# A change to a kernel

A Trainium2 kernel in raw Bass. Each change is traced through the code before it is run; then its result is given, and at the end why.

## The inputs

The reference program's inputs, by name, type and shape:

~~~text
x: float32 [8192, 64]
adj: float32 [8192, 8192]
L0_gnn_W: float32 [2, 128, 64]
L1_gnn_weight: float32 [64, 64]
L1_gnn_bias: float32 [64]
L2_gnn_u: float32 [8192, 64]
L3_gnn_W: float32 [64, 128]
~~~

## The kernel

This version passes the check below. Parts that the changes do not touch are left out, as marked.

~~~python
import concourse.bass as bass
from concourse import mybir
from contextlib import ExitStack
N = 8192
F = 64
P = 128
BLOCK = 512
NB = N // BLOCK
TPB = BLOCK // P
SQUARE = 32
QUARTERS = P // SQUARE
SQUARES = BLOCK // SQUARE
HALF = BLOCK // 2
NT = N // P
SWEEPS = 5
GROUP = 4
NGROUPS = NT // GROUP
X_LOADS = ((0, 0, 4), (1, 4, 8), (3, 8, 16))
SLOT = TPB * BLOCK
SHARED = 5
RING = 8
SLOTS = SHARED + RING
TURN = (14, 15)
FILL_UP = {2: (6, 7, 8, 9, 10, 11, 12, 13), 4: (7, 8, 9, 10, 11, 12, 13)}
FILLS = {2: (1, 1, 3, 1, 1, 1), 4: (3, 1, 2, 1, 0, 0)}
FILL_DOWN = (1, 3, 4, 5, 6, 2, 7, 8, 9)
REUSED_WITHIN = 12
RETAINED = ((NB - 1, NB - 4), (NB - 1, NB - 3), (NB - 1, NB - 2), (NB - 1, NB - 1), (NB - 2, NB - 2))
FILL_LAST = tuple((NB - 1, j) for j in range(NB - 5, NB))
DEGREES_AT = {11: (12, 16), 7: (8, 12), 3: (4, 8), 0: (1, 4)}
DEGREES_LAST = (0, 1)
DEGREE_AFTER = 5
TURNS_AT = {4: (5,), 3: (4, 9), 2: (4, 9), 1: (4, 9), 0: (7, 10, 13)}
ASIDE_ABOVE = {11: 2, 10: 3}
ASIDE_DIAGONAL = NB - 3
DIAGONAL_IN = {3: NB - 1, 4: NB - 2, 5: NB - 3}
FOLDED_LATER = {14: (14, 15), 13: (11, 12, 13)}
SHARE = 1.0
TOGETHER = 2
READY_AT = 4
SEVEN_SWEEPS = (2, 3)
SEVENS_OVER = 5
PLAIN_FIRST = 1
SEVENS_BEFORE_PLAIN = 2
PLAIN_END = {(2, 0): 2, (3, NB - 1): 2}
SUMS = 3
EPS = 1e-5
P_DROP = 0.1
WITH_OWN_OPERAND = (1, 2, 5)
FIRST_CONSTS = 2
LATER_CONSTS = 6
CONSTS_AT = 3
class Row:
    def __init__(self, r):
        self.r = r
        self.sweep = r // NB + 1
        at = r % NB
        upwards = self.sweep in (2, 4, 5)
        self.i = i = NB - 1 - at if upwards else at
        self.half = (self.sweep - 1) % 2
        self.own = self.sweep in WITH_OWN_OPERAND
        self.single = {1: [*range(i + 1, NB), i], 3: [] if i else [i], 5: [*range(i, -1, -1)]}.get(self.sweep, [])
        self.double = {1: [*range(max(0, i - 2), i)], 2: [*range(NB - 1, i, -1)], 3: [*range(i)], 4: [*range(NB - 1, i, -1)]}\
            .get(self.sweep, [])
        self.sevens = []
        if self.sweep in SEVEN_SWEEPS and len(self.double) > SEVENS_OVER:
            first, end = PLAIN_FIRST, len(self.double) - PLAIN_END.get((self.sweep, i), 1)
            between = first + SEVENS_BEFORE_PLAIN
            self.sevens = [j for n, j in enumerate(self.double) if first <= n < end and n != between]
ROWS = [Row(r) for r in range(SWEEPS * NB)]
ROW_OF = {(row.sweep, row.i): row for row in ROWS}
class Block:
    def __init__(self, number, row, j, kind, first, last):
        self.number, self.row, self.j, self.kind, self.first, self.last = number, row, j, kind, first, last
        self.seven = kind == "double" and j in row.sevens
def make_plan():
    plan, count = [], [0]
    def extend(steps):
        for step in steps:
            if callable(step):
                step()
            else:
                plan.append(step)
    def blocks(row, js, kind, at=None):
        for n, j in enumerate(js):
            extend((at or {}).get(n, []))
            whole = {"single": row.single, "double": row.double}.get(kind, js)
            plan.append(("block", Block(count[0], row, j, kind, j == whole[0], j == whole[-1])))
            count[0] += 1
        extend((at or {}).get(len(js), []))
    def late(sweep, i, js, taken=True):
        blocks(ROW_OF[sweep, i], js, "late")
        taking = ("added", plan[-1][1])
        if taken:
            plan.append(taking)
        return taking
    def early(i, js):
        blocks(ROW_OF[1, i], js, "early")
        plan.append(("added_both", plan[-1][1]))
    def row_of(row, post_at, hoisted=False, between=None):
        n_single = 0 if hoisted else len(row.single)
        total = n_single + len(row.double)
        before = [("post", ROWS[row.r - 1])] if row.r % NB or row.sweep == SWEEPS else []
        if row.double:
            post_at = min(post_at, total - 1)
        at = {n: [] for n in range(total + 1)}
        if n_single == 0:
            at[0].append(("first", row))
        if row.own:
            at[min(1, n_single)].append(("turn", row))
        at[min(post_at, total)] += before
        for n in range(1, total + 1):
            at[n] += between(row.i, n) if between else []
        if row.sweep == 4 and row.i in DEGREES_AT:
            at[min(DEGREE_AFTER, total)].append(("degree", row))
        if row.sweep == 2 and row.i not in FILL_UP[2] or row.sweep == 3 and row.i not in (0, *FILL_DOWN, *DIAGONAL_IN.values()):
            at[PLAIN_FIRST + SEVENS_BEFORE_PLAIN if row.sevens else 1].append(lambda: late(row.sweep, row.i, [row.i]))
        if row.sweep == 3 and row.i in DIAGONAL_IN:
            at[1].append(lambda: late(3, DIAGONAL_IN[row.i], [DIAGONAL_IN[row.i]]))
        if n_single:
            at[n_single].insert(0, ("first", row))
# ... lines 122 to 126 left out
        else:
            blocks(row, row.single, "single", at)
    def upwards(sweep, between=None):
        bottom, before = ROW_OF[sweep, NB - 1], ROW_OF[sweep - 1, NB - 1]
        fill = [*FILL_UP[sweep]]
        fills = FILLS[sweep]
        def fill_with(n, taken=True):
            takings = []
            for _ in range(n):
                i = fill.pop()
                takings.append(late(sweep, i, [i], taken))
            return takings
# ... lines 139 to 175 left out
    def downwards(row):
        if row.sweep == 3 and row.i >= 1 and row.i - 1 not in FILL_UP[4] and row.i - 1 not in TURN:
            late(4, row.i - 1, [row.i - 1])
    for row in ROWS[:NB]:
# ... lines 180 to 199 left out
    first, second, third = ROWS[2 * NB: 2 * NB + 3]
# ... lines 201 to 222 left out
    for row in ROWS[2 * NB + 3: 3 * NB]:
# ... lines 224 to 228 left out
    def of_sweep_5(i, n):
        done = i + 1 if n >= READY_AT else i + 2
        def some():
            due[0] += 1 / SHARE
            ready = {k: [j for j in js if j >= done and (k, j) not in FILL_LAST] for k, js in open_blocks.items()}
            while due[0] >= TOGETHER and any(ready.values()):
                k = max(ready, key=lambda k: (min(len(ready[k]), TOGETHER), max([0, *ready[k]]), k))
                js = ready.pop(k)[:TOGETHER]
                due[0] -= len(js)
                open_blocks[k] = [j for j in open_blocks[k] if j not in js]
                late(SWEEPS, k, js)
        def own():
            known = [low for at, (low, _) in DEGREES_AT.items() if at > i or at == i and n > DEGREE_AFTER]
            if known and n in TURNS_AT[min(i, 4)] and unturned and unturned[0].i >= max(done, min(known)):
                plan.append(("turn", unturned.pop(0)))
        return [some, own]
    upwards(4, of_sweep_5)
    unposted = [ROWS[4 * NB - 1]]
    for row in ROWS[4 * NB:]:
        row.single = open_blocks[row.i]
        steps = []
        if row.i == NB - 1 or row.i == NB - 2 or row.i % 2:
            steps = [("post", of) for of in unposted]
            unposted = []
        unposted.append(row)
        if len(row.single) == 1:
            blocks(row, row.single, "single")
            plan.append(("first", row))
            plan.extend(steps)
        else:
            blocks(row, row.single, "single", {1: steps})
            plan.append(("first", row))
        if row.i == 15:
            plan.append(("close_upper", row))
        if row.i == 14:
            plan.append(("degree", row))
        if row.i == 13:
            plan.extend(("scale", of) for of in unturned)
        if row.i == 9:
            plan.extend(("turn", of) for of in unturned)
        if row.i == 5:
            plan.extend(("turn_rest", of) for of in unturned)
    for row in unposted:
        plan.append(("post", row))
    return plan
def with_sevens(plan):
    every = [b for what, b in plan if what == "block" and b.seven]
    columns = {(b.row.sweep, b.j) for b in every}
    of_row = {row.r: [b for b in every if b.row is row] for row in ROWS if row.sevens}
    steps, made = [], set()
    def sums7(following):
        for b in following:
            if b not in made:
                made.add(b)
                steps.append(("sums7", b))
    for what, of in plan:
        steps.append((what, of))
        if what == "post" and of.sweep == 2 and of.i in FOLDED_LATER:
            steps.append(("close_below", of))
        if what == "post" and (of.sweep, of.i) in columns:
            steps.append(("combine", of))
        elif what == "block" and of.seven:
            n, mine = every.index(of), of_row[of.row.r]
            if of is mine[-1]:
                steps.extend([("mix", of.row), ("mixed", of.row)])
            else:
                sums7(b for b in every[n + SUMS:n + SUMS + 1] if b.row is of.row)
                if of is mine[-2]:
                    sums7(of_row.get(of.row.r + 1, [])[:1])
        elif what == "doubles":
            sums7(of_row.get(of.r + 1, [])[:SUMS])
    return steps
def used(row, kind, plan):
    return next(b.number for what, b in plan if what == "block" and b.row is row and b.kind == kind and b.last) + 1
PLAN = with_sevens(make_plan())
BLOCKS = [block for what, block in PLAN if what == "block"]
ADDED = [last for what, last in PLAN if what in ("added", "added_both")]
def sums_in(b):
    i, j = b.row.i, b.j
    aside = j >= NB - ASIDE_ABOVE.get(i, 0) if j > i else i == j >= ASIDE_DIAGONAL
    if j > i:
        return "above" if b.kind == "double" and b.row.sweep == 4 and not aside \
            else "aside" if b.kind == "double" and b.row.sweep == 2 and aside else None
    if aside:
        return "aside" if b.kind == "late" and b.row.sweep == 3 else None
    return "below" if b.row.sweep == 1 and b.kind != "late" else None
PARTS = ("below", "above", "aside")
DEGREE_BLOCKS = [b for b in BLOCKS if sums_in(b)]
DEGREE_OF = {(part, i): [b for b in DEGREE_BLOCKS if b.row.i == i and sums_in(b) == part] for part in PARTS for i in range(NB)}
LATER_ROWS = [i for rows in FOLDED_LATER.values() for i in rows]
DEGREE_GROUPS = [*DEGREES_AT.values(), DEGREES_LAST]
def folded_at_once(part, i):
    return not (part == "below" and i in LATER_ROWS or part == "above" and i == 0)
def make_folds():
    folds = []
    for what, of in PLAN:
        if what == "block" and of in DEGREE_BLOCKS:
            part = sums_in(of)
            if of is DEGREE_OF[part, of.row.i][-1] and folded_at_once(part, of.row.i):
                folds.append((part, of.row.i))
        elif what == "close_below":
            folds.extend(("below", i) for i in FOLDED_LATER[of.i])
        elif what == "close_upper":
            folds.append(("above", 0))
    return folds
FOLDS = make_folds()
def folded_with(rows):
    return max(n + 1 for n, (_, i) in enumerate(FOLDS) if rows[0] <= i < rows[1])
def degree_group(row):
    if row.sweep == SWEEPS:
        return len(DEGREE_GROUPS) - 1
    return [*DEGREES_AT].index(row.i)
class Load:
    def __init__(self, first):
        self.uses, self.slot, self.turn = [first], None, None
def make_loads():
    loads, of, latest = [], [], {}
    for b in BLOCKS:
        at = b.row.i, b.j
# ... lines 348 to 356 left out
def place_loads(loads):
    opened = max(b.number for b in BLOCKS if b.seven)
    free = {slot: -1 if slot >= SHARED else opened for slot in range(SLOTS)}
    turns = {slot: 0 for slot in range(SLOTS)}
    for load in loads:
        first = load.uses[0].number
        slot = min((slot for slot in free if free[slot] < first), key=lambda slot: (free[slot], slot))
        load.slot, load.turn = slot, turns[slot]
        turns[slot] += 1
        free[slot] = load.uses[-1].number
LOADS, LOAD_OF = make_loads()
place_loads(LOADS)
SHIFTED = [row for row in ROWS if row.sweep in (2, 4)]
SEVEN_ROWS = [row for row in ROWS if row.sevens]
SEVEN_BLOCKS = [b for b in BLOCKS if b.seven]
COMBINED = [(row.sweep, row.i) for what, row in PLAN if what == "combine"]
def sums_place(sweep, j):
    return sorted({j for s, j in COMBINED if s == sweep}, reverse=sweep == SEVEN_SWEEPS[0]).index(j)
def rows_with_doubles(r):
    return sum(bool(row.double) for row in ROWS[: r + 1])
def rows_with_first(r):
    return sum(bool(row.single or not row.double) for row in ROWS[: r + 1])
def turned_by_tensor(row):
    return row.sweep == 2 and row.i == NB - 1
def closed_by_tensor(row):
    return row.sweep != 4 or row.i > NB - 4
def posts(r):
    return sum(closed_by_tensor(row) for row in ROWS[: r + 1])
def rows_turned_back(r):
    return sum(not closed_by_tensor(row) for row in ROWS[: r + 1])
def rows_with_own(r):
    return sum(turned_by_tensor(row) for row in ROWS[: r + 1])
def rows_in_squares(r):
    return sum(row.own and not turned_by_tensor(row) for row in ROWS[: r + 1])
def added_to(row):
    return max([n + 1 for n, last in enumerate(ADDED) if last.row is row], default=0)
SPARE = [("spare", 0), ("spare", 1)]
SINGLE = [("single_acc", 0), ("single_acc", 1)]
IDLE_FOR = 24
def make_places():
    singles = {bank: [] for bank in SINGLE}
    for n, (what, of) in enumerate(PLAN):
# ... lines 399 to 404 left out
    place_of, before, last, first = {}, {}, {}, None
    for n, (what, of) in enumerate(PLAN):
# ... lines 407 to 416 left out
        elif what == "turn" and turned_by_tensor(of) or what == "degree":
# ... lines 418 to 433 left out
        before[key] = [last[bank][1]] if bank in last else []
        last[bank] = (n, use)
    return place_of, before
PLACE_OF, USED_BEFORE = make_places()
def make_begun():
    begun, fresh, held_over, count = set(), set(), {}, 0
    for what, of in PLAN:
        if what in ("added", "added_both"):
# ... lines 442 to 453 left out
FRESH, HELD_OVER = make_begun()
def gnn_kernel(nc, adj, x, w_both, w_own, bias, u, identity, ones, out):
    f32 = mybir.dt.float32
    ALU = mybir.AluOpType
    ACT = mybir.ActivationFunctionType
    ctx = ExitStack()
    with ctx:
        def sb(name, shape):
            return ctx.enter_context(nc.sbuf_tensor(name, shape, f32))
        def bank(name):
            return ctx.enter_context(nc.psum_tensor(name, [P, BLOCK], f32))
        def sem(name):
            return ctx.enter_context(nc.semaphore(name))
# ... lines 467 to 471 left out
        store = sb("store", [P, SLOTS * SLOT])
# ... lines 473 to 482 left out
        deg_part = sb("deg_part", [P, 2 * BLOCK])
# ... lines 484 to 499 left out
        def bank_of(key):
            name, n = PLACE_OF[key]
            return banks[name][n]
        mixing = scaled[:, :, :, :].rearrange("p s t f -> p (s t f)")
        def inside(at, *dims):
            base = store[:, at:at + 1]
            return bass.AP(base.tensor, base.offset, [base.ap[0], *([step, count] for step, count in dims), [1, HALF]])
        def sums_at(b):
            n = SEVEN_BLOCKS.index(b) % SUMS
            return n * 3 * BLOCK
        def block_sums(b):
            at = sums_at(b)
            return inside(at, (BLOCK, 2)), inside(at + HALF, (BLOCK, 2)), inside(at + 2 * BLOCK, (HALF, 2))
        def operand_sums(sweep, j):
            at = SUMS * 3 * BLOCK + sums_place(sweep, j) * 4 * 2 * F
            return [store[:, at + n * 2 * F:at + (n + 1) * 2 * F].rearrange("p (t f) -> p t f", t=2) for n in range(4)]
        def below(i):
            return store[:, i * BLOCK:(i + 1) * BLOCK]
        loaded = [sem(f"loaded{i}") for i in range(SLOTS)]
        x_loaded = [sem(f"x_loaded{i}") for i in range(len(X_LOADS))]
        first_consts = sem("first_consts")
        later_consts = sem("later_consts")
        u_loaded = [sem(f"u_loaded{i}") for i in range(2)]
        out_stored = [sem(f"out_stored{i}") for i in range(2)]
        eps_set = sem("eps_set")
        blocks_used = sem("blocks_used")
        turned = sem("turned")
        posted = sem("posted")
# ... lines 528 to 536 left out
        step = sem("step")
# ... lines 538 to 543 left out
        deg_taken = sem("deg_taken")
        var_ready = sem("var_ready")
        first_ready = sem("first_ready")
        norm_ready = sem("norm_ready")
        partial_saved = sem("partial_saved")
        own_ready = sem("own_ready")
        own_scaled = sem("own_scaled")
        squares_ready = sem("squares_ready")
        tanh_ready = sem("tanh_ready")
        sd_ready = sem("sd_ready")
        operand_combined = sem("operand_combined")
        sums_made = sem("sums_made")
        first_product_saved = sem("first_product_saved")
        mix_done = sem("mix_done")
        sevens_taken = sem("sevens_taken")
        other_saved = sem("other_saved")
        sevens_added = sem("sevens_added")
        shift_ready = sem("shift_ready")
        weights_cleared = sem("weights_cleared")
        def data_of(b):
            at = LOAD_OF[b.number].slot * SLOT
            return store[:, at:at + SLOT]
        def wait_loaded(wait_ge, b):
            load = LOAD_OF[b.number]
            wait_ge(loaded[load.slot], 16 * (load.turn + 1))
        def wait_saved(wait_ge, r):
            first = rows_with_doubles(min(r, NB - 1))
            if r < NB and first:
                wait_ge(partial_added, first)
            sevens = sum(row.r <= r for row in SEVEN_ROWS)
            if r >= NB and rows_with_doubles(r) > first + sevens:
                wait_ge(partial_saved, rows_with_doubles(r) - first - sevens)
            if sevens:
                wait_ge(sevens_added, sevens)
        def wait_partial(wait_ge, row):
            if row.sweep == 1:
                return
            before = ROW_OF[row.sweep - 1, row.i]
            if before.double:
                wait_saved(wait_ge, before.r)
        def wait_operand(wait_ge, sweep, j):
            if sweep == 1:
                wait_ge(first_ready, j * TPB // GROUP + 1)
            elif sweep == 2:
                wait_ge(tanh_ready, ROW_OF[1, j].r + 1)
            else:
                wait_ge(norm_ready, ROW_OF[sweep - 1, j].r + 1 - NB)
        def tiles(i):
            return slice(i * TPB, (i + 1) * TPB)
        def half_of(half):
            return slice(half * F, (half + 1) * F)
        def nodes_of(half):
            return slice(half * HALF, (half + 1) * HALF)
        block = ctx.enter_context(nc.Block())
        @block.sync
        def _(sp):
            last_in = {}
            for n, load in enumerate(LOADS):
                b = load.uses[0]
                for piece, (at, first, end) in enumerate(X_LOADS):
                    if at == n:
                        cut = slice(first * GROUP, end * GROUP)
                        sp.dma_start(resid[:, cut, :], x[:, cut, :]).then_inc(x_loaded[piece], 16)
                old = last_in.get(load.slot)
                if old:
                    sp.wait_ge(blocks_used, old.uses[-1].number + 1)
                    for use in old.uses:
                        if use in DEGREE_BLOCKS:
                            sp.wait_ge(deg_added, DEGREE_BLOCKS.index(use) + 1)
                elif load.slot < SHARED:
                    sp.wait_ge(blocks_used, SEVEN_BLOCKS[-1].number + 1)
                last_in[load.slot] = load
                sp.dma_start(store[:, load.slot * SLOT:(load.slot + 1) * SLOT], adj[b.row.i, b.j])\
                    .then_inc(loaded[load.slot], 16)
        @block.gpsimd
        def _(pool):
            pool.memset(w_stack[:, 2:4, :], 0.0).then_inc(weights_cleared, 1)
            pool.memset(deg_quarter[:, :], 0.0).then_inc(deg_cleared, 1)
            for row in ROWS:
                if row.sweep == 3:
                    pool.wait_ge(norm_ready, row.r - 1 - NB)
                    pool.dma_start(u_in[:, row.r % 2], u[:, tiles(row.i), :]).then_inc(u_loaded[row.r % 2], 16)
        @block.tensor
        def _(pe):
            waited = {}
            def wait_new(semaphore, value):
                if waited.get(semaphore.name, 0) < value:
                    waited[semaphore.name] = value
                    pe.wait_ge(semaphore, value)
            def tiles_of(b):
                return data_of(b).rearrange("p (t i) -> p t i", t=TPB)
            def one_product(b, acc):
                stream = tiles_of(b)
                for t in range(TPB):
                    for h in range(2):
                        last = nc.tensor.matmul(
                            acc[half_of(h), 0:HALF], operand[:, b.j * TPB + t, half_of(b.row.half)],
                            stream[:, t, nodes_of(h)], start=b.first and t == 0, stop=b.last and t == TPB - 1)
                return last
            def single(b):
                if b.first:
                    wait_place(("single", b.row.r))
                return one_product(b, single_acc[b.row.r % 2])
            def wait_place(key):
                for what, of in USED_BEFORE[key]:
                    if what == "added":
                        wait_new(added_taken, ADDED.index(of) + 1)
                    elif what == "turn":
                        wait_new(own_ready, rows_with_own(of.r))
                    elif what == "single":
                        wait_new(first_taken, rows_with_first(of.r))
                    elif what == "seven":
                        wait_new(sevens_taken, SEVEN_ROWS.index(of) + 1)
                    else:
                        wait_new(deg_taken, degree_group(of) + 1)
            def two_products(b, acc):
                stream = tiles_of(b)
                for t in range(TPB):
                    for half in range(2):
                        last = nc.tensor.matmul(
                            acc[half_of(half), :], operand[:, b.j * TPB + t, half_of(half)], stream[:, t, :],
                            start=b.first and t == 0, stop=b.last and t == TPB - 1)
                return last
            def seven_products(b):
                wait_new(operand_combined, COMBINED.index((b.row.sweep, b.j)) + 1)
                if b.j == b.row.sevens[0]:
                    wait_place(("seven", b.row.r))
                wait_new(sums_made, SEVEN_BLOCKS.index(b) + 1)
                first_two, last_two = slice(b.j * TPB, b.j * TPB + 2), slice(b.j * TPB + 2, b.j * TPB + 4)
                mine, other = b.row.half, 1 - b.row.half
# ... lines 674 to 690 left out
            def double(b):
                if b.seven:
                    return seven_products(b)
                if b.first and rows_with_doubles(b.row.r - 2):
                    wait_new(sums_ready, rows_with_doubles(b.row.r - 2))
                    wait_saved(wait_new, b.row.r - 2)
                return two_products(b, double_acc[b.row.r % 2])
            group_bank = [None]
            def early_or_late(b):
                if b.first:
                    wait_place(b.number)
                    group_bank[0] = bank_of(b.number)
                return (two_products if b.kind == "early" else one_product)(b, group_bank[0])
            def turn(row):
                wait_new(later_consts, 16 * LATER_CONSTS)
                wait_operand(wait_new, row.sweep, row.i)
                wait_place(("turn", row.r))
                acc = bank_of(("turn", row.r))
                for k in range(2):
                    for h in range(2):
                        t = 2 * h + k
                        last = nc.tensor.matmul(acc[half_of(h), k * P:(k + 1) * P], operand[:, row.i * TPB + t, half_of(row.half)], ident[:, :], start=True, stop=True)
                last.then_inc(turned, 1)
            def post(row):
                if row.double:
                    wait_new(sums_ready, rows_with_doubles(row.r))
# ... lines 717 to 747 left out
            def degrees(row):
                first, end = DEGREE_GROUPS[degree_group(row)]
                wait_new(fold_made, 1)
                wait_new(deg_cleared, 1)
                wait_new(deg_squared, folded_with((first, end)))
                wait_place(("degree", row.r))
                acc = bank_of(("degree", row.r))
                for part in range(len(PARTS)):
                    last = nc.tensor.matmul(acc[:, 0:(end - first) * SQUARES], fold_sb[:, :],
                                            deg_quarter[:, part, first:end].rearrange("p i b -> p (i b)"), start=part == 0, stop=part == len(PARTS) - 1)
                last.then_inc(deg_summed, 1)
            for what, of in PLAN:
                if what == "block":
# ... lines 761 to 764 left out
                    multiply = {"single": single, "double": double, "early": early_or_late, "late": early_or_late}
                    multiply[of.kind](of).then_inc(blocks_used, 1)
                elif what == "turn" and turned_by_tensor(of):
                    turn(of)
                elif what == "post" and closed_by_tensor(of):
# ... lines 770 to 773 left out
        def _(act):
            deviations = [0]
            def deviation(n, slot, kept=1.0):
                deviations[0] += 1
                act.wait_ge(var_ready, deviations[0])
                added = eps[:, 0:1] if kept == 1.0 else eps[:, 1:2]
                nc.scalar.activation(sd[:, slot, 0:n], moments[:, slot, 0:n, 1], ACT.Sqrt, bias=added, scale=kept * kept).then_inc(sd_ready, 1)
            def scale_own(row):
                wait_operand(act.wait_ge, row.sweep, row.i)
                act.wait_ge(deg_taken, 1 + next(n for n, (first, end) in enumerate(DEGREE_GROUPS) if first <= row.i < end))
                if row.r >= (SWEEPS - 1) * NB + 2:
                    act.wait_ge(squares_ready, rows_in_squares(row.r - 2))
                for t in range(TPB):
                    last = nc.scalar.activation(scaled[:, row.r % 2, t], operand[:, row.i * TPB + t, half_of(row.half)],
                                                ACT.Copy, scale=deg_plus[:, row.i, t:t + 1])
                last.then_inc(own_scaled, 1)
# ... lines 790 to 796 left out
            def load_constants():
                act.dma_start(w_stack[upper, 2:SWEEPS:2, :], w_both[upper, 2:SWEEPS:2, :]).then_inc(later_consts, 16)
                act.dma_start(w_stack[upper, 1, :], w_own[lower, 0, :]).then_inc(later_consts, 16)
                act.dma_start(w_stack[lower, 1:4:2, :], w_both[lower, 1:4:2, :]).then_inc(later_consts, 16)
                act.dma_start(w_stack[lower, 4, :], w_own[lower, 1, :]).then_inc(later_consts, 16)
                for to, of in ((bias_sb, bias), (ident, identity)):
                    act.dma_start(to[:], of[:]).then_inc(later_consts, 16)
            for g in range(2, NGROUPS):
                deviation(GROUP, g % 2)
            for what, row in PLAN:
# ... lines 807 to 809 left out
                if what == "mix":
                    n = SEVEN_ROWS.index(row)
                    act.wait_ge(blocks_used, max(b.number for b in SEVEN_BLOCKS if b.row is row) + 1)
                    if n:
                        act.wait_ge(mix_done, n)
                    mine, other = half_of(row.half), half_of(1 - row.half)
                    nc.scalar.copy(mixing[mine, :], both[other, :]).then_inc(first_product_saved, 1)
                    nc.scalar.copy(partial[other, row.i, :], sums[other, :]).then_inc(other_saved, 1)
                elif what == "doubles" and row.sweep > 1 and not row.sevens:
                    act.wait_ge(blocks_used, used(row, "double", PLAN))
                    other = half_of(1 - row.half)
                    nc.scalar.copy(partial[other, row.i, :], double_acc[slot][other, :]).then_inc(partial_saved, 1)
                elif what == "scale" or what == "turn" and row.sweep == SWEEPS and row is not ROWS[-1]:
                    scale_own(row)
                elif what == "turn" and turned_by_tensor(row):
# ... lines 825 to 829 left out
                elif what == "post":
# ... lines 831 to 839 left out
                    if row.sweep in (2, 4):
                        act.wait_ge(shift_ready, SHIFTED.index(row) + 1)
                        for t in range(TPB):
                            at = row.i * TPB + t
# ... lines 844 to 860 left out
        def _(dve):
            steps = [0]
            def link(instruction):
                steps[0] += 1
                instruction.then_inc(step, 1)
                dve.wait_ge(step, steps[0])
            norms = [0]
            def variances(values, n, slot):
                for t in range(n):
                    last = nc.vector.bn_stats(stats[:, slot, t, :], values[:, t, :])
                link(last)
                for t in range(n):
                    last = nc.vector.bn_aggr(moments[:, slot, t, :], stats[:, slot, t, :])
                last.then_inc(var_ready, 1)
            def normalize(values, n, slot):
                norms[0] += 1
                dve.wait_ge(sd_ready, norms[0])
                link(nc.vector.reciprocal(rsd[:, 0:n], sd[:, slot, 0:n]))
                for t in range(n):
                    last = nc.vector.tensor_scalar(centred[:, t, :], values[:, t, :], moments[:, slot, t, 0:1],
                                                   rsd[:, t:t + 1], ALU.subtract, ALU.mult)
                link(last)
            def shifts(row):
                norms[0] += 1
                dve.wait_ge(sd_ready, norms[0])
                if row is not SHIFTED[0]:
                    dve.wait_ge(norm_ready, row.r - NB)
                link(nc.vector.reciprocal(rsd[:, 0:TPB], sd[:, 0, 0:TPB]))
                nc.vector.scalar_tensor_tensor(shift[:, 0:TPB], moments[:, 0, 0:TPB, 0], -1.0, rsd[:, 0:TPB],
                                               ALU.mult, ALU.mult).then_inc(shift_ready, 1)
            def first_variances(g):
                dve.wait_ge(x_loaded[next(n for n, (_, _, end) in enumerate(X_LOADS) if g < end)], 16)
                variances(resid[:, g * GROUP:(g + 1) * GROUP, :], GROUP, g % 2)
            def first_operand(g):
                if g + 1 < NGROUPS:
                    first_variances(g + 1)
                cut = slice(g * GROUP, (g + 1) * GROUP)
                normalize(resid[:, cut, :], GROUP, g % 2)
                nc.vector.tensor_scalar_max(operand[:, cut, 0:F], centred[:, :, :], 0.0).then_inc(first_ready, 1)
            def make_folding():
                dve.wait_ge(later_consts, 16 * LATER_CONSTS)
                link(nc.vector.reduce_sum(lane[:, :], ident[:, :].rearrange("p (q r) -> p r q", q=QUARTERS),
                                          axis=mybir.AxisListType.X))
                nc.vector.tensor_copy(fold_sb[:, :].rearrange("p (q r) -> p q r", q=QUARTERS),
                                      lane[:, :].unsqueeze(1).to_broadcast([P, QUARTERS, SQUARE])).then_inc(fold_made, 1)
            folds = [0]
            def fold(part, i, sums):
                folds[0] += 1
                nc.vector.transpose(deg_part[:, BLOCK:], sums).then_inc(deg_turned, 1)
                dve.wait_ge(deg_turned, folds[0])
                if folds[0] == 1:
                    dve.wait_ge(deg_cleared, 1)
                nc.vector.reduce_sum(deg_quarter[:, PARTS.index(part), i, :], deg_part[:, BLOCK:].rearrange("p (b c) -> p b c", c=SQUARE),
                                     axis=mybir.AxisListType.X).then_inc(deg_squared, 1)
                dve.wait_ge(deg_squared, folds[0])
            def add_below(n, b):
                data, mine = data_of(b), DEGREE_OF["below", b.row.i]
                wait_loaded(dve.wait_ge, b)
                nc.vector.tensor_tensor(deg_part[:, :], data[:, 0:2 * BLOCK], data[:, 2 * BLOCK:], ALU.add).then_inc(deg_added, 1)
                dve.wait_ge(deg_added, n + 1)
                to = below(b.row.i)
# ... lines 922 to 928 left out
            def close_below(row):
                for i in FOLDED_LATER[row.i]:
                    fold("below", i, below(i))
            def add_along(part, n, b):
                acc, data, mine = deg_part[:, :], data_of(b), DEGREE_OF[part, b.row.i]
                wait_loaded(dve.wait_ge, b)
                if b is mine[0]:
                    nc.vector.tensor_tensor(acc, data[:, 0:2 * BLOCK], data[:, 2 * BLOCK:], ALU.add).then_inc(deg_added, 1)
                else:
                    link(nc.vector.tensor_tensor(acc, acc, data[:, 0:2 * BLOCK], ALU.add))
                    nc.vector.tensor_tensor(acc, acc, data[:, 2 * BLOCK:], ALU.add).then_inc(deg_added, 1)
                dve.wait_ge(deg_added, n + 1)
                if b is mine[-1] and folded_at_once(part, b.row.i):
                    close(part, b.row.i)
            def close(part, i):
                link(nc.vector.tensor_tensor(deg_part[:, 0:BLOCK], deg_part[:, 0:BLOCK], deg_part[:, BLOCK:], ALU.add))
                fold(part, i, deg_part[:, 0:BLOCK])
            def add_to(to, got, fresh):
                if fresh:
                    return nc.vector.tensor_copy(to, got)
                return nc.vector.tensor_tensor(to, got, to, ALU.add)
# ... lines 950 to 968 left out
            def wait_stack(row):
                if closed_by_tensor(ROWS[row.r - 2]):
                    dve.wait_ge(posted, posts(row.r - 2))
                else:
                    dve.wait_ge(turned_back, rows_turned_back(row.r - 2))
            def turn_back(row):
                dve.wait_ge(sums_ready, rows_with_doubles(row.r))
                for c in range(F // SQUARE):
                    at = row.half * F + c * SQUARE
                    sums = stack[at:at + SQUARE, row.r % 2, :].rearrange("p (t n) -> p t n", t=TPB)
                    for q in range(QUARTERS):
                        part = slice(q * SQUARE, (q + 1) * SQUARE)
                        last = nc.vector.transpose(by_node[part, :, c * SQUARE:(c + 1) * SQUARE], sums[:, :, part])
                last.then_inc(turned_back, 1)
                dve.wait_ge(turned_back, rows_turned_back(row.r))
            def take_first(row):
# ... lines 985 to 990 left out
                if row.single:
                    dve.wait_ge(blocks_used, used(row, "single", PLAN))
                wait_partial(dve.wait_ge, row)
                if added_to(row):
# ... lines 995 to 1007 left out
                last.then_inc(first_taken, 1)
            def combine(row):
                sweep, j = row.sweep, row.i
                if sweep != SEVEN_SWEEPS[0]:
                    dve.wait_ge(blocks_used, max(b.number for b in SEVEN_BLOCKS if b.row.sweep < sweep) + 1)
                wait_operand(dve.wait_ge, sweep, j)
                wait_operand(dve.wait_ge, sweep + 1, j)
                first_two, last_two = slice(j * TPB, j * TPB + 2), slice(j * TPB + 2, j * TPB + 4)
                mine, other = half_of(row.half), half_of(1 - row.half)
                s1, s2, s3, s4 = operand_sums(sweep, j)
                x11, x12 = operand[:, first_two, other], operand[:, last_two, other]
                x21, x22 = operand[:, first_two, mine], operand[:, last_two, mine]
                link(nc.vector.tensor_tensor(s1, x21, x22, ALU.add))
                link(nc.vector.tensor_tensor(s2, s1, x11, ALU.subtract))
                nc.vector.tensor_tensor(s3, x11, x21, ALU.subtract)
                nc.vector.tensor_tensor(s4, x12, s2, ALU.subtract).then_inc(operand_combined, 1)
            def make_sums(b):
                n, at, out = SEVEN_BLOCKS.index(b), LOAD_OF[b.number].slot * SLOT, sums_at(b)
                if n >= SUMS:
                    dve.wait_ge(blocks_used, SEVEN_BLOCKS[n - SUMS].number + 1)
                wait_loaded(dve.wait_ge, b)
                y12_y22 = inside(at + HALF, (2 * BLOCK, 2), (BLOCK, 2))
                y11_y12 = inside(at, (HALF, 2), (BLOCK, 2))
                t1_t3 = inside(out, (at + HALF - out, 2), (BLOCK, 2))
                y21, y22 = inside(at + 2 * BLOCK, (BLOCK, 2)), inside(at + 2 * BLOCK + HALF, (BLOCK, 2))
                t1, t2, t4 = block_sums(b)
                link(nc.vector.tensor_tensor(t1_t3, y12_y22, y11_y12, ALU.subtract))
                link(nc.vector.tensor_tensor(t2, y22, t1, ALU.subtract))
                nc.vector.tensor_tensor(t4, y21, t2, ALU.subtract).then_inc(sums_made, 1)
            def mix(row):
                n = SEVEN_ROWS.index(row)
                mine = half_of(row.half)
                wait_stack(row)
                wait_partial(dve.wait_ge, row)
                if added_to(row):
                    dve.wait_ge(added_taken, added_to(row))
                dve.wait_ge(blocks_used, max(b.number for b in SEVEN_BLOCKS if b.row is row) + 1)
                stacked = stack[mine, row.r % 2, :]
                nc.vector.tensor_tensor(stacked, sums[mine, :], partial[mine, row.i, :], ALU.add)
                dve.wait_ge(first_product_saved, n + 1)
                link(nc.vector.tensor_tensor(mixing[mine, :], both[mine, :], mixing[mine, :], ALU.add))
                common = mixing[mine, nodes_of(0)]
                link(nc.vector.tensor_tensor(common, common, mixing[mine, nodes_of(1)], ALU.add))
                by_halves = stacked.rearrange("p (h i) -> p h i", h=2)
                nc.vector.tensor_tensor(by_halves, by_halves, common.unsqueeze(1).to_broadcast([F, 2, HALF]), ALU.add).then_inc(mix_done, 1)
            def mixed(row):
                n = SEVEN_ROWS.index(row)
                mine, other = half_of(row.half), half_of(1 - row.half)
                dve.wait_ge(other_saved, n + 1)
                part = partial[other, row.i, :]
                by_halves = part.rearrange("p (h i) -> p h i", h=2)
                second = part[:, nodes_of(1)]
                link(nc.vector.tensor_tensor(by_halves, both[other, nodes_of(0)].unsqueeze(1).to_broadcast([F, 2, HALF]), by_halves, ALU.add))
                link(nc.vector.tensor_tensor(second, both[mine, nodes_of(0)], second, ALU.add))
                nc.vector.tensor_tensor(second, sums[mine, nodes_of(1)], second, ALU.add).then_inc(sevens_taken, 1)
            def take_doubles(row):
                part, other = half_of(row.half), half_of(1 - row.half)
                got = double_acc[row.r % 2]
                if row.single:
                    dve.wait_ge(blocks_used, used(row, "double", PLAN))
                    dve.wait_ge(first_taken, rows_with_first(row.r))
                    before = stack[part, row.r % 2, :]
                else:
                    wait_stack(row)
                    wait_partial(dve.wait_ge, row)
                    if added_to(row):
                        dve.wait_ge(added_taken, added_to(row))
                    dve.wait_ge(blocks_used, used(row, "double", PLAN))
                    before = partial[part, row.i, :]
                    if row.sevens:
                        dve.wait_ge(mix_done, SEVEN_ROWS.index(row) + 1)
                        before = stack[part, row.r % 2, :]
                last = nc.vector.tensor_tensor(stack[part, row.r % 2, :], got[part, :], before, ALU.add)
                last.then_inc(sums_ready, 1)
                if row.sevens:
                    dve.wait_ge(sevens_taken, SEVEN_ROWS.index(row) + 1)
                    to = partial[other, row.i, :]
                    nc.vector.tensor_tensor(to, got[other, :], to, ALU.add).then_inc(sevens_added, 1)
# ... lines 1086 to 1088 left out
            def take_added(last, count):
                row = last.row
                dve.wait_ge(blocks_used, last.number + 1)
                wait_partial(dve.wait_ge, row)
                if count:
                    dve.wait_ge(added_taken, count)
                got = bank_of(("taken", last.number))
                for h in range(2):
                    adding = add_to(partial[half_of(row.half), row.i, nodes_of(h)], got[half_of(h), 0:HALF],
                                    ("added", count, row.sweep) in FRESH)
                adding.then_inc(added_taken, 1)
            def take_both(last, count):
                dve.wait_ge(blocks_used, last.number + 1)
                if count:
                    dve.wait_ge(added_taken, count)
                got = bank_of(("taken", last.number))
                add_to(partial[:, last.row.i, :], got[:, :], ("added", count, 1) in FRESH).then_inc(added_taken, 1)
            def take_degrees(row):
                n = degree_group(row)
                first, end = DEGREE_GROUPS[n]
                dve.wait_ge(deg_summed, n + 1)
                got = bank_of(("degree", row.r))[:, 0:(end - first) * SQUARES]\
                    .rearrange("p (i t q) -> p i t q", i=end - first, q=QUARTERS)
                for q in range(QUARTERS):
                    part = slice(q * SQUARE, (q + 1) * SQUARE)
                    last = nc.vector.tensor_scalar_add(deg_plus[part, first:end], got[part, :, :, q], 1.0)
                last.then_inc(deg_taken, 1)
                dve.wait_ge(deg_taken, n + 1)
                link(nc.vector.reciprocal(rdeg[:, first * TPB:end * TPB], deg_plus[:, first:end, :].rearrange("p i t -> p (i t)")))
            def of_tiles(per_node):
                return per_node.unsqueeze(2).to_broadcast([P, TPB, F])
# ... lines 1120 to 1182 left out
                elif what == "turn" and not turned_by_tensor(of):
# ... lines 1184 to 1214 left out
def kernel(x, adj, L0_gnn_W, L1_gnn_weight, L1_gnn_bias, L2_gnn_u, L3_gnn_W):
# ... lines 1216 to 1218 left out
    def by_partition(a):
        return np.ascontiguousarray(np.asarray(a).reshape(NT, P, F).transpose(1, 0, 2))
# ... lines 1221 to 1237 left out
    aps = {name: nc.dram_tensor("in_" + name, a.shape, mybir.dt.float32, kind="ExternalInput").ap()
           for name, a in arrays.items()}
    aps["out"] = nc.dram_tensor("out_rows", (P, NT, F), mybir.dt.float32, kind="ExternalOutput").ap()
# ... lines 1241 to 1245 left out
~~~

## The check

Each version is built for the chip and then run in the instruction-level simulator with its race detector on. The run must end, and the outputs must be finite and agree with the reference within bounds. A version can fail by a data race, a semaphore race, a deadlock, NaN or inf, wrong values, a read of memory that it has not written, or a refusal by the build. The simulator fills memory that was never written with NaN and refuses most reads of bytes that still belong to an earlier tile.

## Change 1, to the kernel above

~~~diff
--- before.py
+++ after.py
@@ -31,10 +31,9 @@
 DEGREES_LAST = (0, 1)
 DEGREE_AFTER = 5
 TURNS_AT = {4: (5,), 3: (4, 9), 2: (4, 9), 1: (4, 9), 0: (7, 10, 13)}
-ASIDE_ABOVE = {11: 2, 10: 3}
 ASIDE_DIAGONAL = NB - 3
 DIAGONAL_IN = {3: NB - 1, 4: NB - 2, 5: NB - 3}
-FOLDED_LATER = {14: (14, 15), 13: (11, 12, 13)}
+FOLDED_LATER = {13: (11,), 12: (12, 13), 11: (14, 15)}
 SHARE = 1.0
 TOGETHER = 2
 READY_AT = 4
@@ -42,6 +41,7 @@
 SEVENS_OVER = 5
 PLAIN_FIRST = 1
 SEVENS_BEFORE_PLAIN = 2
+ALL_SEVEN_OVER = 8
 PLAIN_END = {(2, 0): 2, (3, NB - 1): 2}
 SUMS = 3
 EPS = 1e-5
@@ -65,7 +65,7 @@
         self.sevens = []
         if self.sweep in SEVEN_SWEEPS and len(self.double) > SEVENS_OVER:
             first, end = PLAIN_FIRST, len(self.double) - PLAIN_END.get((self.sweep, i), 1)
-            between = first + SEVENS_BEFORE_PLAIN
+            between = first + SEVENS_BEFORE_PLAIN if len(self.double) <= ALL_SEVEN_OVER else None
             self.sevens = [j for n, j in enumerate(self.double) if first <= n < end and n != between]
 ROWS = [Row(r) for r in range(SWEEPS * NB)]
 ROW_OF = {(row.sweep, row.i): row for row in ROWS}
@@ -106,7 +106,7 @@
         at = {n: [] for n in range(total + 1)}
         if n_single == 0:
             at[0].append(("first", row))
-        if row.own:
+        if row.own and not row.sevens:
             at[min(1, n_single)].append(("turn", row))
         at[min(post_at, total)] += before
         for n in range(1, total + 1):
@@ -260,9 +260,8 @@
             plan.append(("first", row))
         if row.i == 15:
             plan.append(("close_upper", row))
-        if row.i == 14:
+        if row.i == 12:
             plan.append(("degree", row))
-        if row.i == 13:
             plan.extend(("scale", of) for of in unturned)
         if row.i == 9:
             plan.extend(("turn", of) for of in unturned)
@@ -275,7 +274,7 @@
     every = [b for what, b in plan if what == "block" and b.seven]
     columns = {(b.row.sweep, b.j) for b in every}
     of_row = {row.r: [b for b in every if b.row is row] for row in ROWS if row.sevens}
-    steps, made = [], set()
+    steps, made, combines = [], set(), []
     def sums7(following):
         for b in following:
             if b not in made:
@@ -286,9 +285,14 @@
         if what == "post" and of.sweep == 2 and of.i in FOLDED_LATER:
             steps.append(("close_below", of))
         if what == "post" and (of.sweep, of.i) in columns:
-            steps.append(("combine", of))
-        elif what == "block" and of.seven:
+            combines.append(("combine", of))
+        if what == "block" and of.seven:
             n, mine = every.index(of), of_row[of.row.r]
+            if of is mine[-3]:
+                steps.extend(combines)
+                combines.clear()
+                if of.row.own:
+                    steps.append(("turn", of.row))
             if of is mine[-1]:
                 steps.extend([("mix", of.row), ("mixed", of.row)])
             else:
@@ -296,6 +300,9 @@
                 if of is mine[-2]:
                     sums7(of_row.get(of.row.r + 1, [])[:1])
         elif what == "doubles":
+            if of.r + 1 not in of_row or of.r not in of_row:
+                steps.extend(combines)
+                combines.clear()
             sums7(of_row.get(of.r + 1, [])[:SUMS])
     return steps
 def used(row, kind, plan):
@@ -305,10 +312,9 @@
 ADDED = [last for what, last in PLAN if what in ("added", "added_both")]
 def sums_in(b):
     i, j = b.row.i, b.j
-    aside = j >= NB - ASIDE_ABOVE.get(i, 0) if j > i else i == j >= ASIDE_DIAGONAL
+    aside = i == j >= ASIDE_DIAGONAL
     if j > i:
-        return "above" if b.kind == "double" and b.row.sweep == 4 and not aside \
-            else "aside" if b.kind == "double" and b.row.sweep == 2 and aside else None
+        return "above" if b.kind == "double" and b.row.sweep == 4 else None
     if aside:
         return "aside" if b.kind == "late" and b.row.sweep == 3 else None
     return "below" if b.row.sweep == 1 and b.kind != "late" else None
@@ -511,8 +517,10 @@
             at = sums_at(b)
             return inside(at, (BLOCK, 2)), inside(at + HALF, (BLOCK, 2)), inside(at + 2 * BLOCK, (HALF, 2))
         def operand_sums(sweep, j):
-            at = SUMS * 3 * BLOCK + sums_place(sweep, j) * 4 * 2 * F
-            return [store[:, at + n * 2 * F:at + (n + 1) * 2 * F].rearrange("p (t f) -> p t f", t=2) for n in range(4)]
+            of, at = store, SUMS * 3 * BLOCK + sums_place(sweep, j) * 4 * 2 * F
+            if at == SHARED * SLOT:
+                of, at = deg_part, 0
+            return [of[:, at + n * 2 * F:at + (n + 1) * 2 * F].rearrange("p (t f) -> p t f", t=2) for n in range(4)]
         def below(i):
             return store[:, i * BLOCK:(i + 1) * BLOCK]
         loaded = [sem(f"loaded{i}") for i in range(SLOTS)]
@@ -553,6 +561,7 @@
         sd_ready = sem("sd_ready")
         operand_combined = sem("operand_combined")
         sums_made = sem("sums_made")
+        second_sum_made = sem("second_sum_made")
         first_product_saved = sem("first_product_saved")
         mix_done = sem("mix_done")
         sevens_taken = sem("sevens_taken")
@@ -619,8 +628,15 @@
         def _(pool):
             pool.memset(w_stack[:, 2:4, :], 0.0).then_inc(weights_cleared, 1)
             pool.memset(deg_quarter[:, :], 0.0).then_inc(deg_cleared, 1)
-            for row in ROWS:
-                if row.sweep == 3:
+            for what, of in PLAN:
+                if what == "sums7":
+                    n, at = SEVEN_BLOCKS.index(of), LOAD_OF[of.number].slot * SLOT
+                    _, t2, t4 = block_sums(of)
+                    wait_loaded(pool.wait_ge, of)
+                    pool.wait_ge(second_sum_made, n + 1)
+                    nc.gpsimd.tensor_tensor(t4, inside(at + 2 * BLOCK, (BLOCK, 2)), t2, ALU.subtract).then_inc(sums_made, 1)
+                elif what == "post" and 2 * NB <= of.r + 2 < 3 * NB:
+                    row = ROWS[of.r + 2]
                     pool.wait_ge(norm_ready, row.r - 1 - NB)
                     pool.dma_start(u_in[:, row.r % 2], u[:, tiles(row.i), :]).then_inc(u_loaded[row.r % 2], 16)
         @block.tensor
@@ -1029,11 +1045,10 @@
                 y12_y22 = inside(at + HALF, (2 * BLOCK, 2), (BLOCK, 2))
                 y11_y12 = inside(at, (HALF, 2), (BLOCK, 2))
                 t1_t3 = inside(out, (at + HALF - out, 2), (BLOCK, 2))
-                y21, y22 = inside(at + 2 * BLOCK, (BLOCK, 2)), inside(at + 2 * BLOCK + HALF, (BLOCK, 2))
-                t1, t2, t4 = block_sums(b)
+                y22 = inside(at + 2 * BLOCK + HALF, (BLOCK, 2))
+                t1, t2, _ = block_sums(b)
                 link(nc.vector.tensor_tensor(t1_t3, y12_y22, y11_y12, ALU.subtract))
-                link(nc.vector.tensor_tensor(t2, y22, t1, ALU.subtract))
-                nc.vector.tensor_tensor(t4, y21, t2, ALU.subtract).then_inc(sums_made, 1)
+                nc.vector.tensor_tensor(t2, y22, t1, ALU.subtract).then_inc(second_sum_made, 1)
             def mix(row):
                 n = SEVEN_ROWS.index(row)
                 mine = half_of(row.half)
~~~

### Trace

1. Hunks in order.
   - `ASIDE_ABOVE` goes, and `FOLDED_LATER` becomes 13:(11), 12:(12,13), 11:(14,15).
   - `ALL_SEVEN_OVER = 8` drops the plain middle block for rows with more than 8 doubles.
   - The `turn` of sweep-2 seven rows moves to after `mine[-3]`.
   - The last degree step and the scale step move to row 12 of sweep 5.
   - `combine` steps are queued in `combines`, then flushed after `mine[-3]` or at some `doubles`.
   - `sums_in` loses the sweep-2 aside blocks.
   - `operand_sums` puts one column in `deg_part`.
   - New semaphore `second_sum_made`.
   - Pool follows PLAN, computes t4 and increments `sums_made`; its `u` loads are keyed on `post`.
   - `make_sums` on Vector stops after t2.

2. Which columns need operand sums? Sweep 2 row 9: 6 doubles, n = 1, 2, 4, so j = 14, 13, 11. Row 6: 9 doubles, n = 1..7, j = 14..8. Row 1: n = 1..12, j = 14..3. Row 0: end = 15-2 = 13, again j = 14..3. That makes 12 columns. Sweep 3: row 14 gives j = 1..12, and row 15 (end 13) gives the same 12. Places start at 3*3*512 = 4608 with stride 512. Place 10 ends at 10240 = `SHARED * SLOT`; place 11 equals it and goes to `deg_part` columns 0..511 of 1024. No place 12 exists, so ring slot 5 is untouched.

3. Can `deg_part` be overwritten while it holds (2,3) or (3,12)? The `close_below` folds happen at the posts of sweep-2 rows 13, 12 and 11, before the post of row 3. The aside diagonals enter at sweep-3 rows 3, 4, 5 through `DIAGONAL_IN`, after Vector's `mix` of row (2,0), which has `dve.wait_ge(blocks_used, max(...) + 1)` over that row's sevens. So TensorE has finished reading column 3. For (3,12), combined around rows 13 and 14, the next `deg_part` writer is an "above" block, a double of sweep 4. Vector passes the `mix` of (3,15) first, with the same wait. Before (3,12) is written, the aside folds are complete, each with its `deg_squared` wait. The hazard is closed by the `mix` wait.

4. Do the store places collide with retained lower sums? `below(i)` begins at 512*i. Places 2..6 (j = 12, 11, 10, 9, 8) are `below(11)`..`below(15)`. `below(11)` is folded at post 13, before post 12 can queue combine 12. `below(12)` and `below(13)` are folded at post 12, ahead of combines 11 and 10. `below(14)` and `below(15)` are folded at post 11, ahead of combines 9 and 8. Folding and combining share Vector, and `fold` waits on `deg_turned` after reading its source. Places 0 and 1 lie over rows 9 and 10, and the triple buffers over rows 0..8, all outside `LATER_ROWS` and folded in sweep 1. The new schedule is just early enough.

5. Does a deferred combine come too late for TensorE's `wait_new(operand_combined, ...)`? Row (2,9) needs columns 14, 13, 11. Post 11 falls in row 10, and `doubles` of row 10 flushes because row 10 is not in `of_row`. A later row i needs column i+2 at `mine[-1]`; its post is in row i+1. If that misses row i+1's flush, row i flushes after `mine[-3]`, before `mine[-1]`. Row (2,8): the latest flush is after n = 2 (j = 13), and j = 10 is at n = 5. Row (2,7): flush after n = 4, j = 9 at n = 6. Sweep 3 row 6 needs 1, 2, 4, flushed by `doubles` of row 5. Row (3,14) needs 12 at `mine[-1]`, with flush at j = 10. Every seven row has at least 3 sevens, so `mine[-3]` exists. Row (2,0)'s `doubles` flushes what remains, since row 32 is not a seven row. The placement of `doubles` itself is in left-out lines. `COMBINED` is built from the same PLAN, so the counts follow.

6. Are operands still intact at the delayed combine? Sweep 2's sources for j are first overwritten by the closing of (3,j), and sweep 3's by that of (4,j). All flushes precede these. `combine` retains both `wait_operand` calls, and for sweep 3 the wait on all sweep-2 sevens before reusing places.

7. The split sums. Vector writes t1 and t3, links, then writes t2 and increments `second_sum_made`; Pool waits `n + 1`, reads y21 and t2, and writes t4. With out = 0, t1 is 0..255 and 512..767, t2 is 256..511 and 768..1023, t4 is 1024..1535: disjoint. Vector's t3 lands in y12, and Pool reads y21 in tiles 2 and 3. Could Vector overwrite t2 for n+3 while Pool reads? Vector waits `blocks_used` for block n, which TensorE signals only after `sums_made >= n + 1`, incremented by Pool. The same chain protects y21 from refill and t4 from Pool's next write. `sums_made` now has only Pool as incrementer. Operands are fp32 in SBUF, legal for Pool. The Trainium skill's GPSIMD page warns that consecutive Pool instructions do not order the cores, but here no Pool operation reads another Pool operation's output.

8. Could Pool's wait inside `post` block later sums for ever? For `of.r` = 30..45 it loads rows 32..47, all 16, waiting `norm_ready >= of.r + 1 - NB`, which is completion of `of`. That completion relies on earlier PLAN steps of TensorE, ScalarE and Vector. The old plan had Vector itself wait for this value in `combine` directly after such a post, so no later Vector step feeds it. `finish` is left out, but this wait shows the point for column rows. The load for row r is issued two posts before its reader, and the wait also protects `u_in[:, r % 2]`.

9. Moved `turn`: it stays within its row, and the row's post is in the next row, so `squares_ready` counts keep row order. `turn_in_squares` is left out; its own buffer waits cannot be checked here.

10. Degrees. Row 11 now sums j = 15..12 in sweep 4, and row 10 j = 15..11. Group (8,12) is summed at row 7, after both folds. Group (12,16) at row 11 finds "above" for 12..14 folded and row 15 zero from `deg_quarter`'s memset, ordered by `deg_cleared`. "Aside" keeps only diagonals 13..15. The last group stays after `close_upper`, with `degree` still before `scale` and the turn at row 9. ScalarE's `deg_taken` wait is met by TensorE and Vector at that step.

11. Do the newly seven blocks share loads with a plain use? They are (i,12) for i ≤ 6 in sweep 2 and (i,3) for i ≥ 9 in sweep 3. Their next uses are in sweeps 4 and 5, and neither set is in `RETAINED`. `make_loads` is partly left out, but `REUSED_WITHIN` is 12, so t3's overwrite of y12 should harm no second reader.

12. Weighing: the printed lines yield no fault. The riskiest new access is TensorE's read of the twelfth column in `deg_part` against Vector's next degree sum, closed by `mix`'s `blocks_used` wait. The remaining doubt is in left-out `finish` and `turn_in_squares`. The forecast is a pass.

Verdict before the run: it passes the check (chance of passing: 84 in 100).

### Result

The version passed the check. It also gave the right result on a Trainium2 chip.

## Why change 1 passed

A near version failed with a data race:

~~~text
RaceCondition: Single-core race (core 0)
READ(store) without proper synchronization with prior op WRITE(store) which is DVE instruction #1417, but this READ is only synchronized with DVE instructions through #1416.
Prior Instruction I-15375 : DVE TensorTensor wait:S[norm_ready]>=13 out=[dt.float32@store_set+10240:[[26624, 128], [1, 128]]] in=[dt.float32@operand_set+1600:[[8192, 128], [128, 2], [1, 64]], dt.float32@operand_set+1856:[[8192, 128], [128, 2], [1, 64]]] op=AluOpType.add  update:S[step]++1
[cut]
~~~

From that version to this one:

~~~diff
--- before.py
+++ after.py
@@ -34,5 +34,5 @@
 ASIDE_DIAGONAL = NB - 3
 DIAGONAL_IN = {3: NB - 1, 4: NB - 2, 5: NB - 3}
-FOLDED_LATER = {13: (15,), 12: (13, 14), 11: (11, 12)}
+FOLDED_LATER = {13: (11,), 12: (12, 13), 11: (14, 15)}
 SHARE = 1.0
 TOGETHER = 2
@@ -518,6 +518,8 @@
             return inside(at, (BLOCK, 2)), inside(at + HALF, (BLOCK, 2)), inside(at + 2 * BLOCK, (HALF, 2))
         def operand_sums(sweep, j):
-            at = SUMS * 3 * BLOCK + sums_place(sweep, j) * 4 * 2 * F
-            return [store[:, at + n * 2 * F:at + (n + 1) * 2 * F].rearrange("p (t f) -> p t f", t=2) for n in range(4)]
+            of, at = store, SUMS * 3 * BLOCK + sums_place(sweep, j) * 4 * 2 * F
+            if at == SHARED * SLOT:
+                of, at = deg_part, 0
+            return [of[:, at + n * 2 * F:at + (n + 1) * 2 * F].rearrange("p (t f) -> p t f", t=2) for n in range(4)]
         def below(i):
             return store[:, i * BLOCK:(i + 1) * BLOCK]
~~~

Printed loops give twelve seven columns per sweep: j = 14..3 in sweep 2, 1..12 in sweep 3. `operand_sums` starts at 4608 and steps 512, so place 11 is 10240, exactly `SHARED * SLOT`. That is the first element of ring slot 5, which `place_loads` opens to loads from the start; only slots below `SHARED` stay shut until the last seven block.

The near version lacked the branch `if at == SHARED * SLOT: of, at = deg_part, 0`. The other hunk, `FOLDED_LATER`, only changes when the lower sums are folded; their places in `store` end at 8192, so it does not touch the reported address. Its message names a Vector add writing `store_set+10240`, 128 elements, from `operand_set+1600` and `+1856`. These start at tiles 12 and 14, half 1, two tiles each, hence s1 of column (2,3); `norm_ready>=13` agrees. Nothing in `combine` orders that write with slot 5's loads or readers. The message does not name the reader; likely it is TensorE streaming a block held in slot 5.

In `deg_part` columns 0..511 the next writers are degree sums, issued by Vector. They come after `mix` of (2,0) or (3,15), whose `dve.wait_ge(blocks_used, ...)` covers that row's last seven product. Late `close_below` folds write only columns 512 onwards. The deciding rule is the message's: a read of a place must be ordered after the prior write to it. The chip also gave the right result.

The trace in hindsight. The forecast was right. Step 2 decided it by finding place 11 at 10240 and sending it to `deg_part`; step 3 closed the new home with the `mix` wait. Step 5 has one false sentence: "A later row i needs column i+2 at `mine[-1]`". Row (2,0) ends at column 3, which is i+3, because `PLAN_END` cuts it to 13; the conclusion holds. Steps 5, 6, 8, 9 and 11 rested in part on left-out lines: the placing of `doubles`, `finish`, `turn_in_squares` and `make_loads`. Step 8's old-plan argument covers only column rows, as it says. The pass and the chip run settle those doubts for this version; the unprinted lines remain unread.

To carry over. When a change adds one more entry to a scratch area carved out of a load ring, recompute the last entry's end against the first live slot, then check who next writes any place it is diverted to and which wait orders that writer.
